# Startup loads: edge arrays split by partition range with a separate semaphore for the targets, and weight loads moved to the scalar engine's queue

A Trainium2 kernel in raw Bass, reviewed for correctness before it was run.

## The reference

~~~python
import numpy as np
import jax
import jax.numpy as jnp
def _softmax(x, axis=-1):
    return jax.nn.softmax(x, axis=axis)
def _gelu(x):
    return jax.nn.gelu(x, approximate=True)
def _silu(x):
    return jax.nn.silu(x)
def _sigmoid(x):
    return jax.nn.sigmoid(x)
def _layernorm(x, axis=-1, eps=1e-05):
    m = jnp.mean(x, axis=axis, keepdims=True)
    v = jnp.var(x, axis=axis, keepdims=True)
    return (x - m) / jnp.sqrt(v + eps)
def _scatter_add(tgt, idx, src, axis=0):
    return tgt.at[idx].add(src)
def _segment_sum(src, seg, n):
    return jax.ops.segment_sum(src, seg, n)
kernel_name = 'mk_gnn_preln_d1_gnn_r32_a22cc9'
def setup_inputs(seed: int=0):
    np.random.seed(seed)
    _w = jnp.asarray
    def _rec_inputs():
        import jax
        import jax.numpy as jnp
        _gk = jax.random.key(seed)
        x = -0.000202 + 1 * jax.random.normal(jax.random.fold_in(_gk, 1), (50000, 128), jnp.float32)
        src = jax.random.randint(jax.random.fold_in(_gk, 2), (25000,), 0, 50000, jnp.int32)
        dst = jnp.minimum((50000 * jax.random.uniform(jax.random.fold_in(_gk, 3), (25000,)) ** 2.0).astype(jnp.int32), 49999)
        _o = jnp.argsort(dst, stable=True)
        src = src[_o]
        dst = dst[_o]
        edge_weight = jax.random.uniform(jax.random.fold_in(_gk, 12), (25000,), jnp.float32, 0.0, 0.999998)
        return (x, src, dst, edge_weight)
    x, src, dst, edge_weight = _rec_inputs()
    def _L0_gnn_setup():
        import jax, jax.numpy as jnp
        import numpy as np
        N, E, H = (50000, 25000, 128)
        LN_EPS = 1e-05
        def layer_norm(x, gamma, beta):
            mu = jnp.mean(x, axis=-1, keepdims=True)
            var = jnp.mean((x - mu) ** 2, axis=-1, keepdims=True)
            return (x - mu) * jax.lax.rsqrt(var + LN_EPS) * gamma + beta
        key = jax.random.key(seed)
        ks = jax.random.split(key, 8)
        sc = 1.0 / np.sqrt(2 * H)
        return {'x': jax.random.normal(ks[0], (N, H), dtype=jnp.float32), 'edge_index': jax.random.randint(ks[1], (2, E), 0, N, dtype=jnp.int64), 'edge_weights': jax.random.uniform(ks[2], (E,), dtype=jnp.float32), 'msg_w': jax.random.normal(ks[3], (2 * H, H), dtype=jnp.float32) * sc, 'msg_b': jnp.zeros((H,), jnp.float32), 'msg_g': jnp.ones((H,), jnp.float32), 'msg_beta': jnp.zeros((H,), jnp.float32), 'upd_w': jax.random.normal(ks[4], (2 * H, H), dtype=jnp.float32) * sc, 'upd_b': jnp.zeros((H,), jnp.float32), 'upd_g': jnp.ones((H,), jnp.float32), 'upd_beta': jnp.zeros((H,), jnp.float32), 'gate_w': jax.random.normal(ks[5], (H, 1), dtype=jnp.float32) / np.sqrt(H), 'gate_b': jnp.zeros((1,), jnp.float32)}
    _L0_gnn_all = _L0_gnn_setup()
    _L0_gnn_in = {k: v for k, v in _L0_gnn_all.items() if k in ('msg_w', 'msg_b', 'msg_g', 'msg_beta', 'upd_w', 'upd_b', 'upd_g', 'upd_beta', 'gate_w', 'gate_b')}
    del _L0_gnn_all
    return {'x': x, 'src': src, 'dst': dst, 'edge_weight': edge_weight, 'L0_gnn_msg_w': _L0_gnn_in['msg_w'], 'L0_gnn_msg_b': _L0_gnn_in['msg_b'], 'L0_gnn_msg_g': _L0_gnn_in['msg_g'], 'L0_gnn_msg_beta': _L0_gnn_in['msg_beta'], 'L0_gnn_upd_w': _L0_gnn_in['upd_w'], 'L0_gnn_upd_b': _L0_gnn_in['upd_b'], 'L0_gnn_upd_g': _L0_gnn_in['upd_g'], 'L0_gnn_upd_beta': _L0_gnn_in['upd_beta'], 'L0_gnn_gate_w': _L0_gnn_in['gate_w'], 'L0_gnn_gate_b': _L0_gnn_in['gate_b']}
def reference(x, src, dst, edge_weight, L0_gnn_msg_w, L0_gnn_msg_b, L0_gnn_msg_g, L0_gnn_msg_beta, L0_gnn_upd_w, L0_gnn_upd_b, L0_gnn_upd_g, L0_gnn_upd_beta, L0_gnn_gate_w, L0_gnn_gate_b):
    import jax
    import jax.numpy as jnp
    def _L0_gnn_ref(x, edge_index, edge_weights, msg_w, msg_b, msg_g, msg_beta, upd_w, upd_b, upd_g, upd_beta, gate_w, gate_b):
        import jax, jax.numpy as jnp
        import numpy as np
        N, E, H = (50000, 25000, 128)
        LN_EPS = 1e-05
        def layer_norm(x, gamma, beta):
            mu = jnp.mean(x, axis=-1, keepdims=True)
            var = jnp.mean((x - mu) ** 2, axis=-1, keepdims=True)
            return (x - mu) * jax.lax.rsqrt(var + LN_EPS) * gamma + beta
        num_nodes = x.shape[0]
        src, dst = (edge_index[0], edge_index[1])
        em = jnp.concatenate([x[src], x[dst]], axis=-1)
        em = jax.nn.relu(layer_norm(em @ msg_w + msg_b, msg_g, msg_beta))
        em = em * edge_weights[:, None]
        msgs = jax.ops.segment_sum(em, dst, num_segments=num_nodes)
        counts = jax.ops.segment_sum(jnp.ones((src.shape[0], 1), x.dtype), dst, num_segments=num_nodes)
        valid = (counts > 0).astype(x.dtype)
        messages = msgs / (counts + 1e-08) * valid
        gate = jax.nn.sigmoid(x @ gate_w + gate_b)
        combined = jnp.concatenate([x, messages], axis=-1)
        h_new = jax.nn.relu(layer_norm(combined @ upd_w + upd_b, upd_g, upd_beta))
        return gate * h_new + (1.0 - gate) * x
    edge_index = jnp.stack([src, dst])
    h = jnp.maximum(_layernorm(x, axis=-1), 0.0)
    x = x + _L0_gnn_ref(h, edge_index, edge_weight, L0_gnn_msg_w, L0_gnn_msg_b, L0_gnn_msg_g, L0_gnn_msg_beta, L0_gnn_upd_w, L0_gnn_upd_b, L0_gnn_upd_g, L0_gnn_upd_beta, L0_gnn_gate_w, L0_gnn_gate_b)
    return x
_drawn_inputs = setup_inputs
def setup_inputs(seed=0):
    import zlib
    import numpy as np
    out = dict(_drawn_inputs(seed))
    spreads = {'L0_gnn_msg_b': (0.0, 0.659),
     'L0_gnn_msg_g': (1.0, 0.6),
     'L0_gnn_msg_beta': (0.0, 0.8),
     'L0_gnn_upd_b': (0.0, 0.1),
     'L0_gnn_upd_g': (1.0, 0.2),
     'L0_gnn_upd_beta': (0.0, 0.276)}
    factors = {}
    for name, (base, spread) in spreads.items():
        noise = np.random.default_rng([zlib.crc32(name.encode()), seed]).standard_normal(out[name].shape)
        drawn = base * np.exp(spread * noise) if base else spread * noise
        out[name] = jnp.asarray(drawn.astype(out[name].dtype))
    for name, factor in factors.items():
        out[name] = (out[name] * factor).astype(out[name].dtype)
    return out
~~~

## The kernel before

This version passed the check below.

Parts that the change does not touch are left out, as marked.

~~~python
from contextlib import ExitStack
import concourse.bass as bass
from concourse import mybir
N, E, H = 50000, 25000, 128
P = 128
G = 4
NG = -(-N // (P * G))
LAST_BASE = N - P * G
J = 196
EG = J // G
EPAD = P * J
FULL = E // J
REST = E - FULL * J
RING = 32
REFILL = 3
EPS = 1e-5
FAR = float(1 << 20)
NO_NODE = 1 << 17
EUN = 8
XS = 8
BORDERS1, VIOLATIONS, FLAG, BORDERS2, MATRICES, WEIGHTS, INDICES = 3, 7, 8, 10, 14, 23, 33
f32, bf16, i32 = mybir.dt.float32, mybir.dt.bfloat16, mybir.dt.int32
u32, u8 = mybir.dt.uint32, mybir.dt.uint8
ALU, ACT, AX = mybir.AluOpType, mybir.ActivationFunctionType, mybir.AxisListType
class Group:
    def __init__(self, at, turn=None, un=0, bases=None):
        self.at, self.turn, self.un, self.bases = at, turn, un, bases
    def back(self, k):
        return Group(self.at - k, self.turn, self.un, self.bases)
    def times(self, c, d=0):
        return c * self.at + d if self.turn is None else self.turn * (c * self.un) + (c * self.at + d)
    def rounds(self, c, d=0, ring=4):
        a = c * (self.at // ring) + d
        return a if self.turn is None else self.turn * (c * self.un // ring) + a
class Steps:
    def __init__(self, sem, per):
        self.sem, self.per, self.eng, self.g, self.n = sem, per, None, None, 0
    def begin(self, eng, g):
        self.eng, self.g, self.n = eng, g, 0
    def mark(self, ins):
        self.n += 1
        assert self.n <= self.per
        ins.then_inc(self.sem, 1)
    def wait(self):
        self.eng.wait_ge(self.sem, self.g.times(self.per, self.n))
    def after(self, eng, g, n=None):
        eng.wait_ge(self.sem, g.times(self.per, self.per if n is None else n))
def run_steps(eng, step, n_groups, skew, lead, un, first=0, beside=None):
    turns = (n_groups - 1 - lead) // un
    stop = lead + turns * un
    for s in range(first, lead):
        step(Group(s))
    with eng.Fori(0, turns) as i:
        bases = {}
        for u in range(un):
            step(Group(lead + u, i, un, bases))
    for s in range(stop, n_groups + skew):
# ... lines 58 to 64 left out
def build(nc, x, src, dst, edge_weight, msg_w, msg_b, msg_g, msg_beta, upd_w, upd_b, upd_g, upd_beta,
          gate_w, gate_b, out):
    ctx = ExitStack()
    nc.disable_value_cache = True
    with ctx:
        def sb(name, shape, dt=f32):
            return ctx.enter_context(nc.sbuf_tensor(name, shape, dt))
        def sem(name):
            return ctx.enter_context(nc.semaphore(name))
        def sem4(name):
            return [sem(f"{name}{i}") for i in range(4)]
        sums_dram = nc.dram_tensor("running_sums", (EPAD, H), f32).ap()
        sorted_dram = nc.dram_tensor("sorted_edges", (EPAD, 4), i32).ap()
# ... lines 78 to 87 left out
        junk = sb("junk", [P, 2, G, H], bf16)
        w_all = sb("w_all", [P, 4, H])
        w_u1 = sb("w_u1", [P, H + 1])
        g_msg = sb("g_msg", [P, H])
        be_msg = sb("be_msg", [P, H])
        g_upd = sb("g_upd", [P, H])
        be_upd = sb("be_upd", [P, H])
        ident = sb("ident", [P, P])
        ones = hrow[:, 0, 0, :]
        below = hrow[:, 0, 1, :]
        above = hrow[:, 0, 2, :]
        bias = hrow[0:1, 1:3, :, :].rearrange("p a b h -> p (a b h)")[:, 0:3 * (2 * H + 1)].rearrange(
            "p (c h) -> p c h", c=3)
        bias_sum = sb("bias_sum", [1, 2])
# ... lines 102 to 116 left out
        tail_nb = sb("tail_nb", [P, 1])
        nb = sb("nb", [P, 4, 2 * G])
        ge = sb("ge", [P, 2, G])
        e1 = sb("e1", [P, 4, G])
        gt = sb("gt", [P, 4, G])
        omg = sb("omg", [P, 4, G])
        src_i = sb("src_i", [P, J], i32)
        cont_wb = sb("cont_wb", [P, 2 * J])
        dst_i = cont_wb[:, 0:J].bitcast(i32)
        w_f = cont_wb[:, J:2 * J]
        cw = sb("cw", [P, 4, 2 * G])
        gidx = sb("gidx", [P, J], i32)
        sidx = sb("sidx", [P, J], i32)
        carry_m = sb("carry_m", [P, P])
        tidx = sb("tidx", [P, 3], i32)
        flag_i = sb("flag_i", [1, 1], i32)
        eps_col = sb("eps_col", [P, 1])
        prep = acc[:, :, :, :].rearrange("p a b c -> p (a b c)")
        def pre(i, n=J):
            return prep[:, i * (J + 4):i * (J + 4) + n]
        dst_f, ones_j, run_f, run_b, is_first, is_last, cnt, ok, viol = (pre(i) for i in range(9))
        cont = pre(9, J + 1)
        m2 = at_[:, 0, 0:P]
        dbf = at_[:, 0, P:2 * P]
        dbl = at_[:, 0, 2 * P:3 * P]
        scr = at_[:, 1, 0:P]
        col = at_[:, 1, P:P + 32]
        h_dst = xload
        TAIL_SLOT = EG - RING
        tail_x, tail_h, tail_f, tail_a, tail_o = (
            ring[:, (TAIL_SLOT * 2 * G + k) * H:(TAIL_SLOT * 2 * G + k + 1) * H] for k in range(5))
        keys = ring[:, 0:EPAD]
        keys_i = keys.bitcast(i32)
        smaller = work[:, 0:EPAD // 4].bitcast(u8)
        spare = ring[:, EPAD:EPAD + 5 * J + 8].bitcast(i32)
        rank_i = spare[:, 0:J]
        rec = spare[:, J:5 * J]
        stage_r, stage_e = spare[:, 5 * J:5 * J + 1], spare[:, 5 * J + 4:5 * J + 8]
        pt = ctx.enter_context(nc.psum_tensor("pt", [P, 2, G * H], f32))
        pm = ctx.enter_context(nc.psum_tensor("pm", [P, G, H], f32))
        pa = ctx.enter_context(nc.psum_tensor("pa", [P, G * H], f32))
        py = ctx.enter_context(nc.psum_tensor("py", [P, 2, G, 2 * H], f32))
        s_w = sem("weights_loaded")
        s_e = sem("edges_loaded")
        s_memset = sem("edge_pads_set")
        s_const = sem("constants_built")
        s_prep = sem("prep_done_by_vector")
        s_prep_pe = sem("prep_done_by_tensor")
        s_wready = sem("weights_centred")
        s_b3 = sem("bias_parts_placed")
        s_bsplit = sem("bias_parts_split")
        s_key = sem("sort_keys_loaded")
        s_rank = sem("edges_ranked")
        s_stage = sem("sort_row_staged")
        s_row = sem("sort_row_written")
        s_back = sem("sorted_edges_loaded")
        s_fall = sem("vector_steps_of_sort")
        s_x = [sem(f"x_loaded{i}") for i in range(XS)]
        s_st = sem4("node_rows_stored")
        s_gath = sem4("rows_gathered")
        s_scat = sem4("rows_scattered")
        s_sums = sem4("running_sums_stored")
        s_tx, s_tf, s_to = sem("tail_x_gathered"), sem("tail_sums_gathered"), sem("tail_scattered")
        def stages(kind, names):
            return {n: Steps(sem(f"{kind}_{n}"), per) for n, per in names.items()}
        common = {
            "stats": 2,
            "nb": 1,
            "gain": 3,
            "mix": 1,
            "gamma": 1, "beta": 1,
            "ln": 1, "rstd": 1,
            "h": 1,
            "ht": 1,
            "post": 1,
            "relu": 1,
            "relu_v": 1,
            "final": 1,
            "flip": 1,
            "upd": 1,
        }
        nd = stages("node", common)
        tl = stages("tail", common)
        tl.update(stages("tail", {"msg": 1, "sum": 1, "aflip": 1, "at": 1}))
        ed = stages("edge", {**common, "stats": 4, "h": 2, "ht": 1,
                             "gamma_m": 1, "beta_m": 1,
                             "cw": 1,
# ... lines 204 to 246 left out
        def logs(act, d, s, k, scale=1.0):
            one_mark(d["ln"], act, s, nc.scalar.activation(lnv[:, s.at % 4, 0:k], mv[:, s.at % 4, 0:k, 1], ACT.Ln,
                                                           bias=eps_col[:, :], scale=scale))
        def rstds(act, d, s, k):
            act.wait_ge(d["ln"].sem, s.times(1, 1))
            one_mark(d["rstd"], act, s, nc.scalar.activation(rs[:, s.at % 4, 0:k], lnv[:, s.at % 4, 0:k], ACT.Exp,
                                                             scale=-0.5))
        def minus_mean(dve, d, g, n, factor=-1.0):
            d["rstd"].after(dve, g.back(-1))
            s4 = (g.at + 1) % 4
            one_mark(d["nb"], dve, g, nc.vector.scalar_tensor_tensor(
                nb[:, s4, 0:n], mv[:, s4, 0:n, 0], factor, rs[:, s4, 0:n], ALU.mult, ALU.mult))
        def h_rows(g, dest, rows, at):
            s4 = (g.at + 1) % 4
            for m in range(rows.shape[1]):
                last = nc.scalar.activation(dest[:, m, :], rows[:, m, :], ACT.Relu, bias=nb[:, s4, at + m:at + m + 1],
                                            scale=rs[:, s4, at + m:at + m + 1])
            return last
# ... lines 265 to 273 left out
                                                             scale=-1.0))
        def gated_relu(act, d, g, n=G, first=0, done=True):
            if first == 0:
                d["beta"].after(act, g)
            for k in range(first, n):
                last = nc.scalar.activation(t_buf[:, g.at % 4, k, :], t_buf[:, g.at % 4, k, :], ACT.Relu,
                                            scale=gt[:, g.at % 4, k:k + 1])
            if done:
                one_mark(d["relu"], act, g, last)
        def gain(dve, d, g, which, n=G):
            L, b = d["gain"], g.at % 4
            if which == 0:
                d["post"].after(dve, g)
                L.begin(dve, g)
                L.mark(nc.vector.tensor_scalar(e1[:, b, 0:n], ge[:, g.at % 2, 0:n], 1.0, None, ALU.add))
            elif which == 1:
                L.wait()
                L.mark(nc.vector.reciprocal(gt[:, b, 0:n], e1[:, b, 0:n]))
            else:
                L.wait()
                L.mark(nc.vector.tensor_scalar(omg[:, b, 0:n], gt[:, b, 0:n], -1.0, 1.0, ALU.mult, ALU.add))
        def mix_row(g, k, h, xr, dest):
            return nc.vector.scalar_tensor_tensor(dest[:, k, :], h[:, k, :], omg[:, g.at % 4, k:k + 1], xr[:, k, :],
                                                  ALU.mult, ALU.add)
        def over_rows(v, n=G):
            return v[:, :].unsqueeze(1).to_broadcast([P, n, H])
        def by_std(t, prod, slot, at, row, n=G, before_last=None):
            for k in range(n):
                if k == n - 1 and before_last is not None:
                    before_last()
                last = nc.vector.scalar_tensor_tensor(t[:, k, :], prod[:, k, 0:H], rs[:, slot, at + k:at + k + 1],
                                                      row[:, :], ALU.mult, ALU.mult)
            return last
        def beta(dve, d, g, t, by, n=G, name="beta", after="gamma"):
            d[after].after(dve, g)
            one_mark(d[name], dve, g, nc.vector.tensor_tensor(t, t, over_rows(by, n), ALU.add))
        def final(eng, vec, d, g, dest, n=G):
            d["relu"].after(eng, g)
            one_mark(d["final"], eng, g, vec.tensor_tensor(dest, dest, t_buf[:, g.at % 4, 0:n, :], ALU.add))
        block = ctx.enter_context(nc.Block())
        @block.sync
        def _(sp):
            sp.wait_ge(s_memset, 1)
            for dest, a in ((src_i, src), (dst_i, dst), (w_f, edge_weight)):
                sp.dma_start(dest[0:FULL, :], a[0:FULL * J].rearrange("(p j) -> p j", j=J)).then_inc(s_e, 16)
                sp.dma_start(dest[FULL:FULL + 1, 0:REST], a[FULL * J:E].rearrange("(p j) -> p j", p=1)).then_inc(s_e, 16)
            sp.dma_start(w_all[:, 0:2, :], msg_w.rearrange("(a p) h -> p a h", p=P)).then_inc(s_w, 16)
            sp.dma_start(w_all[:, 2:4, :], upd_w.rearrange("(a p) h -> p a h", p=P)).then_inc(s_w, 16)
            sp.dma_start(w_u1[:, H:H + 1], gate_w).then_inc(s_w, 16)
            sp.dma_start(bias[0:1, 0, 0:H], msg_b.rearrange("(a h) -> a h", a=1)).then_inc(s_w, 16)
            sp.dma_start(bias[0:1, 0, H:2 * H], upd_b.rearrange("(a h) -> a h", a=1)).then_inc(s_w, 16)
            sp.dma_start(bias[0:1, 0, 2 * H:2 * H + 1], gate_b.rearrange("(a h) -> a h", a=1)).then_inc(s_w, 16)
            for dest, a in ((g_msg, msg_g), (be_msg, msg_beta), (g_upd, upd_g), (be_upd, upd_beta)):
                sp.dma_start(dest[:, :], a.partition_broadcast(P)).then_inc(s_w, 16)
            def base(g):
                return LAST_BASE if g.turn is None and g.at == NG - 1 else g.times(P * G)
            def rows(t, g):
                b = base(g)
                v = t[b:b + P * G, :] if g.turn is None else t[bass.ds(b, P * G), :]
                return v.rearrange("(p k) h -> p k h", k=G)
            def node_step(s):
                if live(s, NG):
                    if beyond(s, XS):
                        nd["mix"].after(sp, s.back(XS))
                    sp.dma_start(xload[:, s.at % XS], rows(x, s)).then_inc(s_x[s.at % XS], 16)
                g = s.back(XS)
                if live(g, NG):
                    nd["final"].after(sp, g)
                    if g.turn is None and g.at == NG - 1:
                        q = g.back(1)
                        sp.wait_ge(s_st[q.at % 4], q.rounds(16, 16))
                    sp.dma_start(rows(out, g), o[:, g.at % 4]).then_inc(s_st[g.at % 4], 16)
            for g in range(XS):
                node_step(Group(g))
            sp.wait_ge(s_bsplit, 1)
            sp.dma_start(bias3[:, :], bias_b[0:1, :, :]).then_inc(s_b3, 16)
            run_steps(sp, node_step, NG, XS, 9, 8, first=XS)
            sums_v = sums_dram.rearrange("(p j) h -> p j h", j=J)
            def edge_step(g):
                ed["sum"].after(sp, g)
                c = g.times(G)
                v = sums_v[:, c:c + G, :] if g.turn is None else sums_v[:, bass.ds(c, G), :]
                sp.dma_start(v, acc[:, g.at % 4]).then_inc(s_sums[g.at % 4], 16)
            run_steps(sp, edge_step, EG, 0, 9, 4)
            for i in range(4):
                sp.wait_ge(s_st[i], 16 * len(range(i, NG, 4)))
                sp.wait_ge(s_sums[i], 16 * len(range(i, EG, 4)))
                sp.wait_ge(s_scat[i], 16 * G * len(range(i, EG, 4)))
            sp.wait_ge(s_to, 16)
        @block.gpsimd
        def _(pool):
            nc.gpsimd.memset(ones[:, :], 1.0)
            nc.gpsimd.memset(eps_col[:, :], EPS)
            nc.gpsimd.memset(ones3[:, :], 1.0)
            nc.gpsimd.iota(tidx[:, 2:3], [[0, 1]], base=0, channel_multiplier=J).then_inc(s_const, 1)
            pool.wait_ge(s_const, 1)
            nc.gpsimd.affine_select(out=ident[:, :], in_=ones[:, :], compare_op=ALU.is_equal, fill=0.0, base=0,
                                    pattern=[[1, P]], channel_multiplier=-1)
            nc.gpsimd.affine_select(out=below[:, :], in_=ones[:, :], compare_op=ALU.is_gt, fill=0.0, base=0,
                                    pattern=[[1, P]], channel_multiplier=-1)
            nc.gpsimd.affine_select(out=above[:, :], in_=ones[:, :], compare_op=ALU.is_gt, fill=0.0, base=0,
                                    pattern=[[-1, P]], channel_multiplier=1).then_inc(s_const, 1)
            pool.wait_ge(s_prep, FLAG)
            unordered = pool.value_load(flag_i[0:1, 0:1], min_val=0, max_val=1)
            with pool.If(unordered > 0):
                pool.dma_start(keys_i[:, 0:E], dst.partition_broadcast(P)).then_inc(s_key, 16)
                pool.wait_ge(s_rank, 1)
                last_row = pool.to_reg(EPAD - 1)
# ... lines 382 to 396 left out
            if_tail = dict(bounds_check=N - 1, oob_is_err=False)
            def gather(dest, rows, idx, s):
                pool.indirect_dma_start(out=dest, out_offset=None, in_=rows,
                                        in_offset=bass.IndirectOffsetOnAxis(ap=idx, axis=0),
                                        **(if_tail if rows is x else {})).then_inc(s, 16)
# ... lines 402 to 404 left out
            def gather_row(g, n):
                if n == 0 and g >= 4:
                    pool.wait_ge(s_gath[g % 4], 2 * G * 16 * (g // 4))
                c = g * G + n % G
                gather(slot(Group(g), n // G)[:, n % G, :], x, (gidx if n >= G else src_i)[:, c:c + 1], s_gath[g % 4])
            done = 0
            for g in range(NG):
# ... lines 412 to 414 left out
                done = upto
                nd["relu_v"].after(pool, Group(g))
                final(pool, nc.gpsimd, nd, Group(g), o[:, g % 4])
            for g in range(4):
                ed["h"].after(pool, Group(g), 1)
                for n in range(G):
                    gather_row(g + RING, n)
            refills = [(g, n) for g in range(RING, EG) for n in range(0 if g >= RING + 4 else G, 2 * G)]
            for i in range(4):
                pool.wait_ge(s_st[i], 16 * len(range(i, NG, 4)))
            refilled = 0
            for g in range(EG):
                if g == EG - 2:
                    for i in range(4):
                        pool.wait_ge(s_sums[i], 16 * len(range(i, EG, 4)))
                    gather(tail_f, sums_dram, tidx[:, 2:3], s_tf)
                final(pool, nc.gpsimd, ed, Group(g), o[:, g % 4])
                upto = min(len(refills), (g + 1) * REFILL)
                for row in refills[refilled:upto]:
                    gather_row(*row)
                refilled = upto
                pool.wait_ge(ed["final"].sem, g + 1)
                for k in range(G):
                    c = g * G + k
                    scatter(o[:, g % 4, k, :], sidx[:, c:c + 1], s_scat[g % 4])
                if g == TAIL_SLOT:
                    gather(tail_x, x, tidx[:, 0:1], s_tx)
            pool.wait_ge(tl["final"].sem, 1)
            scatter(tail_o, tidx[:, 1:2], s_to)
            pool.wait_ge(s_to, 16)
        @block.vector
        def _(dve):
            prep_n = [0]
            def link(ins):
                prep_n[0] += 1
                ins.then_inc(s_prep, 1)
                dve.wait_ge(s_prep, prep_n[0])
            nc.vector.memset(src_i[:, :], 0)
            nc.vector.memset(dst_i[:, :], NO_NODE)
            nc.vector.memset(w_f[:, :], 0.0).then_inc(s_memset, 1)
            nc.vector.memset(cont[:, :], 0.0)
            nc.vector.memset(mv[:, :, :, :], 1.0)
            link(nc.vector.memset(ones_j, 1.0))
            dve.wait_ge(s_e, 6 * 16)
            dve.wait_ge(s_const, 2)
            def node_step(s):
                g = s.back(4)
                fin, new = live(g, NG), live(s, NG)
                if fin:
                    gain(dve, nd, g, 0)
                r = s.back(6)
                if live(r, NG):
                    nd["beta"].after(dve, r)
                    b = r.at % 4
                    one_mark(nd["relu_v"], dve, r, nc.vector.tensor_scalar(
                        t_buf[:, b, G - 1, :], t_buf[:, b, G - 1, :], 0.0, gt[:, b, G - 1:G], ALU.max, ALU.mult))
                if new:
                    dve.wait_ge(s_x[s.at % XS], s.rounds(16, 16, XS))
                    L = nd["stats"]
                    row_stats(L, s, xload[:, s.at % XS, 0:1], 0)
                if fin:
                    gain(dve, nd, g, 1)
                if new:
                    row_stats(L, s, xload[:, s.at % XS, 1:2], 1)
                if fin:
                    gain(dve, nd, g, 2)
                if live(s.back(1), NG):
                    minus_mean(dve, nd, s.back(1), G)
                if new:
                    L.begin(dve, s)
                    L.mark(row_stats(L, s, xload[:, s.at % XS, 2:4], 2))
                if fin:
                    if beyond(g, 4):
                        dve.wait_ge(s_st[g.at % 4], g.rounds(16))
                    nd["rstd"].after(dve, s)
                    one_mark(nd["gamma"], dve, g, by_std(t_buf[:, g.at % 4], py[:, g.at % 2], s.at % 4, G, g_upd, G,
                                                         L.wait if new else None))
                elif new:
                    L.wait()
                if new:
                    aggregate(L, s, G)
                if fin:
                    nd["gain"].after(dve, g)
                    for k in range(G):
                        last = mix_row(g, k, hrow[:, g.at % 4], xload[:, g.at % XS], o[:, g.at % 4])
                    one_mark(nd["mix"], dve, g, last)
                    beta(dve, nd, g, t_buf[:, g.at % 4], be_upd)
            def border_columns():
                link(nc.vector.tensor_copy(dst_f, dst_i[:, :]))
                nc.vector.tensor_scalar(dbf, ones[:, :], dst_f[:, 0:1], None, ALU.mult)
                link(nc.vector.tensor_scalar(dbl, ones[:, :], dst_f[:, J - 1:J], None, ALU.mult))
# ... lines 506 to 519 left out
            with dve.If(unordered > 0):
# ... lines 521 to 547 left out
                rec_v = rec[:, :].rearrange("p (j c) -> p j c", c=4)
                nc.vector.tensor_copy(rec_v[:, :, 0], src_i[:, :])
                nc.vector.tensor_copy(rec_v[:, :, 1], dst_i[:, :])
                nc.vector.tensor_copy(rec_v[:, :, 2].bitcast(f32), w_f[:, :]).then_inc(s_rank, 1)
                dve.wait_ge(s_back, 16)
                nc.vector.tensor_copy(src_i[:, :], rec_v[:, :, 0])
                nc.vector.tensor_copy(dst_i[:, :], rec_v[:, :, 1])
                nc.vector.tensor_copy(w_f[:, :], rec_v[:, :, 2].bitcast(f32)).then_inc(s_rank, 1)
                dve.wait_ge(s_rank, 2)
            with dve.Else():
# ... lines 558 to 577 left out
            node_step(Group(1))
            dve.wait_ge(s_w, 10 * 16)
            nc.vector.reduce_sum(bias_sum[0:1, 0:2], bias[0:1, 0, 0:2 * H].rearrange("p (a h) -> p a h", a=2), AX.X)
            link(nc.vector.reduce_sum(wmean[:, :], w_all[:, :, :], AX.X))
            nc.vector.tensor_scalar(bias_sum[0:1, :], bias_sum[0:1, :], 1.0 / H, None, ALU.mult)
            link(nc.vector.tensor_scalar(wmean[:, :], wmean[:, :], 1.0 / H, None, ALU.mult))
            for a in range(4):
                nc.vector.tensor_scalar(w_all[:, a, :], w_all[:, a, :], wmean[:, a:a + 1], None, ALU.subtract)
            for a in range(2):
                last = nc.vector.tensor_scalar(bias[0:1, 0, a * H:(a + 1) * H], bias[0:1, 0, a * H:(a + 1) * H],
                                               bias_sum[0:1, a:a + 1], None, ALU.subtract)
            link(last)
            nc.vector.tensor_copy(w_u1[:, 0:H], w_all[:, 2, :])
            link(nc.vector.tensor_copy(bias_b[0:1, 0, :], bias[0:1, 0, :]))
            link(nc.vector.tensor_tensor(bias[0:1, 1, :], bias[0:1, 0, :], bias_b[0:1, 0, :], ALU.subtract))
            link(nc.vector.tensor_copy(bias_b[0:1, 1, :], bias[0:1, 1, :]))
            link(nc.vector.tensor_tensor(bias[0:1, 2, :], bias[0:1, 1, :], bias_b[0:1, 1, :], ALU.subtract))
            nc.vector.tensor_copy(bias_b[0:1, 2, :], bias[0:1, 2, :]).then_inc(s_bsplit, 1)
            dve.wait_ge(s_bsplit, 1)
            assert prep_n[0] == WEIGHTS, prep_n
# ... lines 598 to 606 left out
            nc.vector.tensor_scalar(col[:, 16:17], col[:, 10:11], float(J), None, ALU.is_equal)
            nc.vector.tensor_tensor(cnt, cnt, w_f[:, :], ALU.mult)
            nc.vector.tensor_scalar(ok[:, 0:J - 1], cont[:, 1:J], -1.0, 1.0, ALU.mult, ALU.add)
            nc.vector.tensor_scalar(ok[:, J - 1:J], col[:, 15:16], -1.0, 1.0, ALU.mult, ALU.add)
# ... lines 611 to 630 left out
            def edge_step(s):
# ... lines 632 to 640 left out
                if new:
                    dve.wait_ge(s_gath[s.at % 4], s.rounds(2 * G * 16, 2 * G * 16))
                    at = slot_base(dve, s)
                    L = ed["stats"]
# ... lines 645 to 654 left out
                if live(q, EG):
                    if beyond(q, 4):
                        dve.wait_ge(s_sums[q.at % 4], q.rounds(16))
                    ed["rstd"].after(dve, s)
                    one_mark(ed["gamma_m"], dve, q, by_std(acc[:, q.at % 4], pm, s.at % 4, 2 * G, g_msg))
                if new:
                    L.begin(dve, s)
# ... lines 662 to 669 left out
                if summing:
                    ed["msgw"].after(dve, m)
                    before = acc[:, (m.at - 1) % 4, G - 1, :]
                    S = ed["sum"]
# ... lines 674 to 691 left out
                if fin:
                    ed["rstd"].after(dve, s)
                    one_mark(ed["gamma"], dve, g, by_std(t_buf[:, g.at % 4], py[:, g.at % 2], s.at % 4, 3 * G, g_upd))
                if live(q, EG):
                    beta(dve, ed, q, acc[:, q.at % 4], be_msg, G, "beta_m", "gamma_m")
                if fin:
                    beta(dve, ed, g, t_buf[:, g.at % 4], be_upd)
                if live(q, EG):
                    weights = cw[:, q.at % 4, G:2 * G]
                    ed["cw"].after(dve, q)
                    ed["beta_m"].after(dve, q)
                    one_mark(ed["msgw"], dve, q, nc.vector.scalar_tensor_tensor(
                        acc[:, q.at % 4], acc[:, q.at % 4], 0.0, weights.unsqueeze(2).to_broadcast([P, G, H]),
                        ALU.max, ALU.mult))
            run_steps(dve, node_step, NG, 6, 9, 8, first=4, beside=edge_step)
            z = Group(0)
            tx, th = tail_x.unsqueeze(1), tail_h.unsqueeze(1)
            def tail_step(s):
                L = tl["stats"]
                if s.at == 1:
                    dve.wait_ge(s_tx, 16)
                    L.begin(dve, z)
                    L.mark(nc.vector.bn_stats(tail_st[:, :], tail_x))
                elif s.at == 2:
                    L.wait()
                    L.mark(nc.vector.bn_aggr(tail_mv[:, 0, :], tail_st[:, :]))
                elif s.at == 4:
                    tl["rstd"].after(dve, z)
                    one_mark(tl["nb"], dve, z, nc.vector.scalar_tensor_tensor(
                        tail_nb[:, :], tail_mv[:, 0, 0:1], -1.0, tail_rs[:, 0:1], ALU.mult, ALU.mult))
            run_steps(dve, edge_step, EG, 7, 2 * EUN, EUN, first=6, beside=tail_step)
            tl["msg"].after(dve, z)
            dve.wait_ge(s_tf, 16)
            one_mark(tl["sum"], dve, z, nc.vector.tensor_tensor(tail_a, pm[:, 0, :], tail_f, ALU.add))
            for k in range(3):
                gain(dve, tl, z, k, 1)
            tl["gain"].after(dve, z)
            one_mark(tl["mix"], dve, z, mix_row(z, 0, th, tx, tail_o.unsqueeze(1)))
            ed["final"].after(dve, Group(EG - 1))
            dve.wait_ge(tl["rstd"].sem, 2)
            one_mark(tl["gamma"], dve, z, nc.vector.scalar_tensor_tensor(
                t_buf[:, 0, 0, :], py[:, 0, 0, 0:H], tail_rs[:, 1:2], g_upd[:, :], ALU.mult, ALU.mult))
            beta(dve, tl, z, t_buf[:, 0, 0:1], be_upd, 1)
            final(dve, nc.vector, tl, z, tail_o.unsqueeze(1), 1)
        @block.scalar
        def _(act):
            nc.scalar.preload_act_table_set("natural_log_exp_and_others")
            act.wait_ge(s_prep, BORDERS1)
            def evacuate(d, g, dest, source, func, stage, flip):
                d[flip].after(act, g)
                one_mark(d[stage], act, g, nc.scalar.activation(dest, source, func))
            def node_step(s):
                r = s.back(6)
                if live(r, NG):
                    gated_relu(act, nd, r, 1, done=False)
                if live(s.back(1), NG):
                    nd["stats"].after(act, s.back(1))
                if live(s.back(4), NG):
                    nd["post"].after(act, s.back(4))
                logs(act, nd, s, 2 * G)
                filling = not beyond(s, 4)
                if filling:
                    rstds(act, nd, s, 2 * G)
                g = s.back(2)
                if live(g, NG):
                    evacuate(nd, g, ht_dst[:, g.at % 4, :], pt[:, g.at % 2, :], ACT.Copy, "ht", "flip")
                if not filling:
                    rstds(act, nd, s, 2 * G)
                if live(r, NG):
                    gated_relu(act, nd, r, G - 1, first=1)
                g = s.back(1)
                if live(g, NG):
                    nd["nb"].after(act, g)
                    one_mark(nd["h"], act, g, h_rows(g, hrow[:, g.at % 4], xload[:, g.at % XS], 0))
                if live(s.back(3), NG):
                    post(act, nd, s.back(3), (s.at + 1) % 4, G)
            def edge_step(s):
                if live(s.back(1), EG):
                    ed["stats"].after(act, s.back(1))
                if live(s.back(6), EG):
                    ed["post"].after(act, s.back(6))
                if live(s.back(3), EG):
                    ed["square_m"].after(act, s.back(3))
                logs(act, ed, s, 4 * G, 1.0 / H)
                g = s.back(2)
                if live(g, EG):
                    ed["flip"].after(act, g)
                    nc.scalar.activation(ht_src[:, g.at % 2, :], pt[:, 0, :], ACT.Copy)
                rstds(act, ed, s, 4 * G)
                if live(g, EG):
# ... lines 782 to 787 left out
                if live(g, EG):
                    ed["nb"].after(act, g)
                    at = slot_base(act, g)
                    H_ = ed["h"]
# ... lines 792 to 803 left out
            def tail_std(n):
                nc.scalar.activation(tail_ln[:, n:n + 1], tail_mv[:, n, 1:2], ACT.Ln, bias=eps_col[:, :]
                                     ).then_inc(tl["ln"].sem, 1)
                act.wait_ge(tl["ln"].sem, n + 1)
                nc.scalar.activation(tail_rs[:, n:n + 1], tail_ln[:, n:n + 1], ACT.Exp, scale=-0.5
                                     ).then_inc(tl["rstd"].sem, 1)
            def tail_step(s):
# ... lines 811 to 813 left out
                elif s.at == 5:
                    tl["nb"].after(act, z)
                    one_mark(tl["h"], act, z, nc.scalar.activation(tail_h, tail_x, ACT.Relu, bias=tail_nb[:, :],
                                                                   scale=tail_rs[:, 0:1]))
            run_steps(act, edge_step, EG, 7, 2 * EUN, EUN, first=6, beside=tail_step)
# ... lines 819 to 828 left out
        def _(pe):
            def flip(dest, rows):
                for k in range(rows.shape[1]):
                    last = nc.tensor.transpose(dest[:, k * H:(k + 1) * H], rows[:, k, :], ident[:, :])
                return last
            def put_bias(dest, lo, hi):
                n = dest.shape[1]
                nc.tensor.matmul(dest, ones3[:, :], bias3[:, lo:hi].unsqueeze(1).to_broadcast([3, n, hi - lo]),
                                 start=True, stop=False)
            def spread(dest, column_spread):
                return nc.tensor.matmul(dest, column_spread, ident[:, :], start=True, stop=True)
            pe.wait_ge(s_const, 2)
            pe.wait_ge(s_prep, BORDERS1)
            spread(pm[:, 0, :], dbf).then_inc(s_prep_pe, 1)
# ... lines 843 to 850 left out
            def node_step(s):
# ... lines 852 to 856 left out
                if live(g, NG):
# ... lines 858 to 862 left out
                    for k in range(G):
                        last = nc.tensor.matmul(py[:, g.at % 2, k, 0:H + 1], ht_dst[:, g.at % 4, k * H:(k + 1) * H],
                                                w_u1[:, :], start=False, stop=k % 2 == 1)
                    one_mark(nd["upd"], pe, g, last)
            def edge_step(s):
                g = s.back(2)
                if live(g, EG):
# ... lines 870 to 873 left out
                    for k in range(G):
                        nc.tensor.matmul(pm[:, k, :], ht_src[:, g.at % 2, k * H:(k + 1) * H], w_all[:, 0, :],
                                         start=False, stop=False)
                        last = nc.tensor.matmul(pm[:, k, :], ht_dst[:, (g.at + NG) % 4, k * H:(k + 1) * H], w_all[:, 1, :],
                                                start=False, stop=k == G - 1)
                    one_mark(ed["msg"], pe, g, last)
# ... lines 880 to 889 left out
                if live(g, EG):
# ... lines 891 to 897 left out
                    for k in range(G):
                        nc.tensor.matmul(py[:, g.at % 2, k, 0:H], at_[:, g.at % 2, k * H:(k + 1) * H], w_all[:, 3, :],
                                         start=False, stop=False)
                        last = nc.tensor.matmul(py[:, g.at % 2, k, 0:H + 1], ht_dst[:, (g.at + NG) % 4, k * H:(k + 1) * H],
                                                w_u1[:, :], start=False, stop=k % 2 == 1)
                    one_mark(ed["upd"], pe, g, last)
            node_step(Group(0))
# ... lines 905 to 918 left out
            put_bias(py[:, 0, 0:1, 0:H + 1], H, 2 * H + 1)
            nc.tensor.matmul(py[:, 0, 0, 0:H], at_[:, 1, 0:H], w_all[:, 3, :], start=False, stop=False)
            nc.tensor.matmul(py[:, 0, 0, 0:H + 1], ht_dst[:, 0, 0:H], w_u1[:, :], start=False, stop=True
                             ).then_inc(tl["upd"].sem, 1)
INPUTS = ["x", "src", "dst", "edge_weight"] + ["L0_gnn_" + n for n in (
    "msg_w", "msg_b", "msg_g", "msg_beta", "upd_w", "upd_b", "upd_g", "upd_beta", "gate_w", "gate_b")]
def kernel(**inputs):
    import numpy as np
# ... lines 927 to 930 left out
    for name in INPUTS:
        a = np.ascontiguousarray(inputs[name])
        arrays[f"in_{name}"] = a
        args.append(nc.dram_tensor(f"in_{name}", a.shape, mybir.dt.from_np(a.dtype), kind="ExternalInput").ap())
    out = nc.dram_tensor("out", (N, H), f32, kind="ExternalOutput").ap()
# ... lines 936 to 939 left out
~~~

## The change

The change shortens the start of the kernel. The edge targets load first and get their own semaphore `s_dst`, so the vector engine can begin border and order preparation as soon as `dst_i` is in place, while the sources and edge weights are still arriving on `s_e`. The 127 full rows are split at `WIDE = 112`, so that the larger DMA has a partition count divisible by 16 and spreads over all DMA engines. Weights, biases and layer-norm rows are issued from the scalar engine, which leaves the sync queue to the edge arrays and the node rows.

~~~diff
--- before.py
+++ after.py
@@ -10,8 +10,9 @@
 EG = J // G
 EPAD = P * J
 FULL = E // J
 REST = E - FULL * J
+WIDE = 112
 RING = 32
 REFILL = 3
 EPS = 1e-5
 FAR = float(1 << 20)
@@ -156,8 +157,9 @@
         pm = ctx.enter_context(nc.psum_tensor("pm", [P, G, H], f32))
         pa = ctx.enter_context(nc.psum_tensor("pa", [P, G * H], f32))
         py = ctx.enter_context(nc.psum_tensor("py", [P, 2, G, 2 * H], f32))
         s_w = sem("weights_loaded")
+        s_dst = sem("targets_loaded")
         s_e = sem("edges_loaded")
         s_memset = sem("edge_pads_set")
         s_const = sem("constants_built")
         s_prep = sem("prep_done_by_vector")
@@ -313,19 +315,13 @@
         block = ctx.enter_context(nc.Block())
         @block.sync
         def _(sp):
             sp.wait_ge(s_memset, 1)
-            for dest, a in ((src_i, src), (dst_i, dst), (w_f, edge_weight)):
-                sp.dma_start(dest[0:FULL, :], a[0:FULL * J].rearrange("(p j) -> p j", j=J)).then_inc(s_e, 16)
-                sp.dma_start(dest[FULL:FULL + 1, 0:REST], a[FULL * J:E].rearrange("(p j) -> p j", p=1)).then_inc(s_e, 16)
-            sp.dma_start(w_all[:, 0:2, :], msg_w.rearrange("(a p) h -> p a h", p=P)).then_inc(s_w, 16)
-            sp.dma_start(w_all[:, 2:4, :], upd_w.rearrange("(a p) h -> p a h", p=P)).then_inc(s_w, 16)
-            sp.dma_start(w_u1[:, H:H + 1], gate_w).then_inc(s_w, 16)
-            sp.dma_start(bias[0:1, 0, 0:H], msg_b.rearrange("(a h) -> a h", a=1)).then_inc(s_w, 16)
-            sp.dma_start(bias[0:1, 0, H:2 * H], upd_b.rearrange("(a h) -> a h", a=1)).then_inc(s_w, 16)
-            sp.dma_start(bias[0:1, 0, 2 * H:2 * H + 1], gate_b.rearrange("(a h) -> a h", a=1)).then_inc(s_w, 16)
-            for dest, a in ((g_msg, msg_g), (be_msg, msg_beta), (g_upd, upd_g), (be_upd, upd_beta)):
-                sp.dma_start(dest[:, :], a.partition_broadcast(P)).then_inc(s_w, 16)
+            for dest, a, landed in ((dst_i, dst, s_dst), (src_i, src, s_e), (w_f, edge_weight, s_e)):
+                for lo, hi in ((0, WIDE), (WIDE, FULL)):
+                    sp.dma_start(dest[lo:hi, :], a[lo * J:hi * J].rearrange("(p j) -> p j", j=J)).then_inc(landed, 16)
+                sp.dma_start(dest[FULL:FULL + 1, 0:REST], a[FULL * J:E].rearrange("(p j) -> p j", p=1)
+                             ).then_inc(landed, 16)
             def base(g):
                 return LAST_BASE if g.turn is None and g.at == NG - 1 else g.times(P * G)
             def rows(t, g):
                 b = base(g)
@@ -454,9 +450,9 @@
             nc.vector.memset(w_f[:, :], 0.0).then_inc(s_memset, 1)
             nc.vector.memset(cont[:, :], 0.0)
             nc.vector.memset(mv[:, :, :, :], 1.0)
             link(nc.vector.memset(ones_j, 1.0))
-            dve.wait_ge(s_e, 6 * 16)
+            dve.wait_ge(s_dst, 3 * 16)
             dve.wait_ge(s_const, 2)
             def node_step(s):
                 g = s.back(4)
                 fin, new = live(g, NG), live(s, NG)
@@ -734,8 +730,17 @@
             beta(dve, tl, z, t_buf[:, 0, 0:1], be_upd, 1)
             final(dve, nc.vector, tl, z, tail_o.unsqueeze(1), 1)
         @block.scalar
         def _(act):
+            act.dma_start(w_all[:, 0:2, :], msg_w.rearrange("(a p) h -> p a h", p=P)).then_inc(s_w, 16)
+            act.dma_start(w_all[:, 2:4, :], upd_w.rearrange("(a p) h -> p a h", p=P)).then_inc(s_w, 16)
+            act.wait_ge(s_const, 2)
+            act.dma_start(bias[0:1, 0, 0:H], msg_b.rearrange("(a h) -> a h", a=1)).then_inc(s_w, 16)
+            act.dma_start(bias[0:1, 0, H:2 * H], upd_b.rearrange("(a h) -> a h", a=1)).then_inc(s_w, 16)
+            act.dma_start(bias[0:1, 0, 2 * H:2 * H + 1], gate_b.rearrange("(a h) -> a h", a=1)).then_inc(s_w, 16)
+            act.dma_start(w_u1[:, H:H + 1], gate_w).then_inc(s_w, 16)
+            for dest, a in ((g_msg, msg_g), (be_msg, msg_beta), (g_upd, upd_g), (be_upd, upd_beta)):
+                act.dma_start(dest[:, :], a.partition_broadcast(P)).then_inc(s_w, 16)
             nc.scalar.preload_act_table_set("natural_log_exp_and_others")
             act.wait_ge(s_prep, BORDERS1)
             def evacuate(d, g, dest, source, func, stage, flip):
                 d[flip].after(act, g)
~~~

## The check

The check is the build for the chip, then a run in the instruction-level simulator with its race detector on. The run must end, and the outputs must be finite and agree with the reference within bounds. The ways it can end:

A. it passes
B. a data race: two accesses to the same memory (SBUF, PSUM or DRAM) that nothing orders, a PSUM bank conflict among them
C. a semaphore race: a wait that different increments can meet, or an increment or clear that is not ordered with a wait and can change what the wait sees
D. deadlock or hang: instructions wait on each other for ever, whether the build finds the cycle, the simulator stops, or the run times out
E. NaN or inf turns up in an output or on the way
F. wrong values: finite, but they differ from the reference by more than the check allows
G. a read of memory that was never written or still holds another tile's data, or an access out of bounds
H. the build refuses the kernel: no space, an operand or instruction that the hardware rules do not allow, or a check of the builder such as low-precision accumulation
I. the chip stops the program with an error

## The review, before the run

**Shapes of the split.** `FULL = 25000 // 196 = 127` and `REST = 108`. The pieces are rows 0–111, rows 112–126, and row 127 with 108 elements. Their sources are `a[0:21952]`, `a[21952:24892]` and `a[24892:25000]`, which cover the array exactly once. The Trainium skill's page on DMA bandwidth and descriptors explains the motive: 127 partitions run on one engine and 112 on sixteen. Safe.

**Pads.** The sync engine still waits with `sp.wait_ge(s_memset, 1)` before the DMAs write over the memsets of `src_i`, `dst_i` and `w_f`. Safe.

**`s_dst`.** Three DMAs of 16 make 48, and the vector engine waits for `3 * 16`, the full total. Of the loaded edge arrays, `dst_f`, `dbf` and `dbl` read only `dst_i`, so the early border work is ordered after its loads.

**`s_w`.** The scalar queue issues 2 + 3 + 1 + 4 = 10 DMAs, and `dve.wait_ge(s_w, 10 * 16)` still takes the full total. `w_all`, `w_u1`, `g_msg`, `be_msg`, `g_upd` and `be_upd` have their own allocations, so losing the wait on `s_memset` costs nothing. `bias` lies in slots 1 and 2 of `hrow`, with 771 of 1024 elements used. `ones`, `below` and `above` are in slot 0, and the bias loads also follow `act.wait_ge(s_const, 2)`. Safe.

**Deadlock.** The scalar engine's new wait needs only two increments by gpsimd, which come before any wait by gpsimd on another engine. `BORDERS1` needs `s_dst` and `s_const`. There is no cycle.

**`s_e`: the weak place.** It now counts three DMAs into `src_i` and three into `w_f`, 96 in all. The old `dve.wait_ge(s_e, 6 * 16)` stood ahead of all the vector preparation. Every later user had the order from it, the vector engine directly and gpsimd through `s_prep`. The diff replaces that wait with `s_dst` and adds no other wait on `s_e`. No remaining visible line waits on it.

These are the readers that no longer have the order from `s_e`:
- Gpsimd gathers with `(gidx if n >= G else src_i)[:, c:c + 1]` as the index. Its visible chain is `pool.wait_ge(s_prep, FLAG)` and later stage semaphores. Of these, the wait for `FLAG` proves only that `dst_i` landed.
- The vector engine runs `nc.vector.tensor_tensor(cnt, cnt, w_f[:, :], ALU.mult)` after the weights are centred. Among the waits before it are those on `s_dst`, `s_const`, `s_x`, `s_w` and `s_prep`, and none of them is on `s_e`.
- In the sort branch, `rec_v[:, :, 0]` and `rec_v[:, :, 2]` copy `src_i` and `w_f`. This branch is not taken for sorted inputs.

**Indirect orders.** The `x` rows are issued later on the same sync queue, and the vector engine waits on `s_x`. That need not prove the earlier DMAs landed: it does not when the later DMA runs on fewer engines. The DMA page says completion is not FIFO per issuing engine and that only the full count means a DMA's data is there. The kernel itself treats its queue this way: it waits on `s_st` before the last, overlapping store.

The sync engine's wait on `s_bsplit` is not a wait on `s_e`. Its final waits list `s_st`, `s_sums`, `s_scat` and `s_to` only.

**How it would show.** In time order the loads probably finish microseconds before the reads, so the values would likely come out right. Both tensors are also memset, so neither NaN nor an unwritten read is expected. The race detector does not accept luck: a DMA write and a read with no semaphore path between them is a data race. One escape is a wait on `s_e` in a passage left out. Such a wait would have been redundant in the earlier version, because the vector engine's wait already covered everybody.

**Numerics.** The arithmetic is unchanged.

**Least trust:** the replaced line `dve.wait_ge(s_dst, 3 * 16)`, which leaves the loads of `src_i` and `w_f` without a wait on `s_e`.

Chances: A 11%, B 81%, C 2%, D 1%, E 0.5%, F 2%, G 1%, H 1%, I 0.5%.

Forecast: B

## The result

The version failed with a semaphore race.

~~~text
SemaphoreRace: The program ends on core 0 but no engine of the core is ordered after these semaphore increments. Wait for each on core 0 before the program ends (a plain Pool drain also waits for Pool's own DMAs):
  semaphore $102 edges_loaded: SP (I-57) (incremented it to 32), SP (I-58) (incremented it to 48), SP (I-59) (incremented it to 64), 1 more, and last SP (I-61) (incremented it to 96)
~~~

## The repair

A later version passed the same check. Against the failing version:

~~~diff
--- before.py
+++ after.py
@@ -506,18 +506,19 @@
             link(nc.vector.reduce_sum(col[:, 0:1], viol, AX.X))
             dve.wait_ge(s_prep_pe, 1)
             link(nc.vector.scalar_tensor_tensor(scr, pm[:, 0, :], dst_f[:, J - 1:J], below[:, :],
                                                 ALU.is_lt, ALU.mult, accum_out=col[:, 1:2]))
             link(nc.vector.tensor_tensor(col[:, 2:3], col[:, 0:1], col[:, 1:2], ALU.add))
             assert prep_n[0] == VIOLATIONS, prep_n
             dve.wait_ge(s_prep_pe, 2)
             link(nc.vector.tensor_scalar(flag_i[0:1, 0:1], pm[0:1, 2, 0:1], 1.0, None, ALU.min))
             assert prep_n[0] == FLAG, prep_n
+            dve.wait_ge(s_e, 6 * 16)
             unordered = dve.value_load(flag_i[0:1, 0:1], min_val=0, max_val=1)
             with dve.If(unordered > 0):
                 fall = [0]
                 def flink(ins, n=None):
                     fall[0] += 1
                     ins.then_inc(s_fall, 1)
                     dve.wait_ge(s_fall, fall[0] if n is None else n)
                 nc.vector.memset(keys[:, E:EPAD], float(NO_NODE))
                 nc.vector.memset(rec[:, :], 0)
@@ -727,19 +728,18 @@
             dve.wait_ge(tl["rstd"].sem, 2)
             one_mark(tl["gamma"], dve, z, nc.vector.scalar_tensor_tensor(
                 t_buf[:, 0, 0, :], py[:, 0, 0, 0:H], tail_rs[:, 1:2], g_upd[:, :], ALU.mult, ALU.mult))
             beta(dve, tl, z, t_buf[:, 0, 0:1], be_upd, 1)
             final(dve, nc.vector, tl, z, tail_o.unsqueeze(1), 1)
         @block.scalar
         def _(act):
             act.dma_start(w_all[:, 0:2, :], msg_w.rearrange("(a p) h -> p a h", p=P)).then_inc(s_w, 16)
             act.dma_start(w_all[:, 2:4, :], upd_w.rearrange("(a p) h -> p a h", p=P)).then_inc(s_w, 16)
-            act.wait_ge(s_const, 2)
             act.dma_start(bias[0:1, 0, 0:H], msg_b.rearrange("(a h) -> a h", a=1)).then_inc(s_w, 16)
             act.dma_start(bias[0:1, 0, H:2 * H], upd_b.rearrange("(a h) -> a h", a=1)).then_inc(s_w, 16)
             act.dma_start(bias[0:1, 0, 2 * H:2 * H + 1], gate_b.rearrange("(a h) -> a h", a=1)).then_inc(s_w, 16)
             act.dma_start(w_u1[:, H:H + 1], gate_w).then_inc(s_w, 16)
             for dest, a in ((g_msg, msg_g), (be_msg, msg_beta), (g_upd, upd_g), (be_upd, upd_beta)):
                 act.dma_start(dest[:, :], a.partition_broadcast(P)).then_inc(s_w, 16)
             nc.scalar.preload_act_table_set("natural_log_exp_and_others")
             act.wait_ge(s_prep, BORDERS1)
             def evacuate(d, g, dest, source, func, stage, flip):
~~~

## Which parts matter

Each of these was run through the same check:

- only the part of the repair at lines 515 to 515 (from `unordered = dve.value_load(flag_i[0:1, 0:1], min_val=0, max_val=1)`) of the failing version: passed the check
- only the part of the repair at lines 736 to 736 (from `act.wait_ge(s_const, 2)`) of the failing version: failed with a semaphore race, as before

## Why

**The cause.** The replaced line on the vector engine is the fault. Before the change, `dve.wait_ge(s_e, 6 * 16)` awaited all six edge loads. The change split the full rows of each array in two, moved the loads of `dst_i`, now three, to `s_dst`, and put `dve.wait_ge(s_dst, 3 * 16)` in the old place. The semaphore `s_e` still receives six increments of 16: three from the loads of `src_i` and three from the loads of `w_f`. Nothing shown waits for them any more.

**The message.** Six increments raise `edges_loaded` to 16, 32, 48, 64, 80 and 96. The tool names the ones reaching 32, 48 and 64, "1 more", and the last, reaching 96. All come from SP, which issues these loads. At the end of the program no engine was ordered after them. The last waits of the sync engine cover `s_st`, `s_sums`, `s_scat` and `s_to`, but not `s_e`, so they do not close the gap.

**The data behind it.** The same missing wait leaves users of the two tensors without a wait on `s_e`. The vector engine reads `w_f` in `nc.vector.tensor_tensor(cnt, cnt, w_f[:, :], ALU.mult)`, and gpsimd uses `src_i` as a gather index. If no engine is ordered after an increment, no reader is ordered after that load by its semaphore. The check printed only the end-of-program finding.

**The repair.** The part at line 515 adds `dve.wait_ge(s_e, 6 * 16)` just before `unordered = dve.value_load(flag_i[0:1, 0:1], min_val=0, max_val=1)`. Run alone, it passed. It awaits the full total of 96, so the vector engine is ordered after all six loads. It cannot close a cycle, because the sync engine issues them after waiting only for `s_memset`, which the vector engine raises earlier.

The wait is more than a way to quiet the check. It stands before the sort branch, which copies `src_i` and `w_f`, and before the multiplication by `w_f`. The border work on `dst_i` still starts early, so the purpose of the change survives. A wait added only at the end of the sync program would satisfy the wording of the message and leave the sort branch's copies of `src_i` and `w_f` unordered (not run).

For gpsimd the visible chain is thinner. Its `pool.wait_ge(s_prep, FLAG)` is met by an increment that precedes the new wait on the vector engine, so that wait alone does not prove `src_i` landed. Any later link before the first gathers lies in lines left out. The passing run is the only evidence for it.

Removing `act.wait_ge(s_const, 2)` has nothing to do with the fault. Run alone, that part failed with a semaphore race as before.

**Not settled.** The list does not name the increment to 16, and nothing shown says why. Nor does the output tell whether the checker would also have reported a data race on `src_i` or `w_f`, or why it did not do so first.

## On a chip

It could do harm in the sort branch: a load that lands late would let the kernel read the memset zeros or part-loaded rows of `src_i` or `w_f`, and give wrong values without an error. This rests on the code and on the Trainium skill's page on DMA bandwidth and descriptors, by which a DMA's full completion count shows that its data is there. No chip run is shown, and the reads come well after the loads are issued, so a run might often come out right.

## The review in hindsight

The review named the cause exactly: the replaced wait, the six increments on `s_e` totalling 96, and the absence of any remaining waiter. It chose another letter, B at 81%, and gave C only 2%.

The sentence "a DMA write and a read with no semaphore path between them is a data race" agrees with the check's own wording of B. The step that went wrong is going from it straight to the forecast, which took for granted that the readers had no semaphore path to the loads. It did not ask what an awaited-by-nobody semaphore means by itself.

The facts were already in the review. It wrote "No remaining visible line waits on it", and that the sync engine's final waits "list `s_st`, `s_sums`, `s_scat` and `s_to` only". Those closing waits show the kernel taking care that its outstanding stores and scatters are awaited before the program ends. DMA increments with no waiter are reported as a semaphore race here, in a message which does not mention readers of the data, and that possibility should have moved some of the weight from B to C.

## What to carry to other kernels

When a change splits one DMA semaphore into two, list for each of them every increment and every wait, and look for a semaphore that is raised but no longer awaited. Here the checker objected to such increments at the end of the program, in a message that names no reader of the data. Put the missing wait before the first use of the loaded data, with the full total, and then follow engines that learn of it only through another semaphore: an increment made before the new wait carries none of its order.
